# A change to a kernel

A Trainium2 kernel in raw Bass. Each change is traced through the code before it is run; then its result is given, and at the end why.

## The inputs

From the reference program:

~~~python
kernel_name = 'mk_conv_seq_d2_conv_nhwc512_r2_66afb5'
~~~

The reference program's inputs, by name, type and shape:

~~~text
x: float32 [2, 32, 32, 256]
L0_conv_gamma: float32 [256]
L0_conv_beta: float32 [256]
L0_conv_wq: float32 [256, 256]
L0_conv_bq: float32 [256]
L0_conv_wk: float32 [256, 256]
L0_conv_bk: float32 [256]
L0_conv_wv: float32 [256, 256]
L0_conv_bv: float32 [256]
L0_conv_wp: float32 [256, 256]
L0_conv_bp: float32 [256]
L1_conv_gn_gamma: float32 [256]
L1_conv_gn_beta: float32 [256]
L1_conv_wq: float32 [256, 256]
L1_conv_bq: float32 [256]
L1_conv_wk: float32 [256, 256]
L1_conv_bk: float32 [256]
L1_conv_wv: float32 [256, 256]
L1_conv_bv: float32 [256]
L1_conv_wo: float32 [256, 256]
L1_conv_bo: float32 [256]
~~~

## The kernel

This version passes the check below.

~~~python
from contextlib import ExitStack
import concourse.bass as bass
from concourse import mybir
F32 = mybir.dt.float32
F32R = mybir.dt.float32r
ALU = mybir.AluOpType
ACT = mybir.ActivationFunctionType
AX_X = mybir.AxisListType.X
P = 128
GROUPS = 32
EPS = (1e-5, 1e-6)
BANK = 512
VECTORS = ("gamma", "beta", "bv", "bq", "bk", "bp")
WIDE = VECTORS[3:]
def two_attention_layers(nc, x, layers, vectors, out):
    IMAGES, N, C = x.shape
    LAYERS = len(layers)
    UNITS = IMAGES * LAYERS
    KC = C // P
    NB = N // P
    HALVES = N // BANK
    CHUNKS = UNITS * HALVES
    QB = BANK // P
    PER_GROUP = C // GROUPS
    WX = C + 2
    VX = 2 * C + 2
    SCALE = C ** -0.5
    NV = len(VECTORS)
    NR = NB // 2
    TQ = KC * HALVES
    RING = 4
    TILES = 12
    assert C == 256 and N == 1024 and IMAGES == 2 and LAYERS == 2
    x_rows = x.rearrange("b (p k) c -> b p k c", k=NB)
    vectors_of_layer = vectors.rearrange("(a l v) c -> a l v c", a=1, v=NV)
    out_rows = out.rearrange("b (p k) c -> b p k c", k=NB)
    def tile_of(c, kb):
        return (c * NB + kb) % TILES
    ring_order = [("t", 0, h, k) for h in range(HALVES) for k in range(KC)]
    ring_order += [("S", 0, kb) for kb in range(NB)]
    ring_order += [("V", 0, m) for m in range(NB)]
    ring_order += [("S", 1, kb) for kb in range(NB)]
    ring_order += [("O", 0, j) for j in range(2)]
    ring_order += [("t", 1, 0, k) for k in range(KC)]
    for u in range(1, UNITS):
        ring_order += [("V", u, m) for m in range(NB)]
        ring_order += [("S", 2 * u, kb) for kb in range(NB)]
        ring_order += [("t", u, 1, k) for k in range(KC)]
        ring_order += [("S", 2 * u + 1, kb) for kb in range(NB)]
        if u < UNITS - 1:
            ring_order += [("t", u + 1, 0, k) for k in range(KC)]
    ring_order += [("O", CHUNKS - 1, j) for j in range(QB)]
    ring_place = {tile: n for n, tile in enumerate(ring_order)}
    with ExitStack() as ctx:
        def sb(name, shape, dt=F32, stack=ctx):
            return stack.enter_context(nc.sbuf_tensor(name, shape, dt))
        def ps(name):
            return ctx.enter_context(nc.psum_tensor(name, [P, BANK], F32))
        def sem(name):
            return ctx.enter_context(nc.semaphore(name))
        ident = sb("ident", [P, P])
        group_mean = sb("group_mean", [P, P])
        minus_half = sb("minus_half", [P, KC])
        xnat = sb("xnat", [P, IMAGES, NB, C])
        vec_cols = sb("vec_cols", [P, KC, LAYERS * NV])
        A_hi = sb("A_hi", [P, LAYERS, KC, C], F32R)
        A_lo = sb("A_lo", [P, LAYERS, KC, C], F32R)
        Wx_hi = sb("Wx_hi", [P, LAYERS, KC, WX], F32R)
        Wx_lo = sb("Wx_lo", [P, LAYERS, KC, WX], F32R)
        U0, D0, NATT = 0, KC, KC + 1
        att = sb("att", [P, LAYERS, NATT])
        eps = sb("eps", [P, LAYERS])
        out_bias = sb("out_bias", [P, LAYERS, C])
        xraw = sb("xraw", [P, KC, N])
        xn_hi = sb("xn_hi", [P, KC, N], F32R)
        xn_lo = sb("xn_lo", [P, KC, N], F32R)
        t_hi = sb("t_hi", [P, KC, N], F32R)
        t_lo = sb("t_lo", [P, KC, N], F32R)
        V = [sb(f"V{i}", [P, NB, VX], F32R) for i in range(2)]
        w_row = sb("w_row", [P, NB])
        R = sb("R", [P, BANK])
        neg_max = sb("neg_max", [P, QB])
        neg_less = sb("neg_less", [P, QB])
        neg_shift = sb("neg_shift", [P, QB])
        S = sb("S", [P, TILES, BANK])
        row_inv = sb("row_inv", [P, 2])
        bn = sb("bn", [P, KC, NR, 6])
        mv = sb("mv", [P, KC, 2])
        gmean = sb("gmean", [P, KC])
        dev = sb("dev", [P, KC])
        dev2 = sb("dev2", [P, KC])
        var_c = sb("var_c", [P, KC])
        var_e = sb("var_e", [P, KC])
        r0 = sb("r0", [P, KC])
        r0sq = sb("r0sq", [P, KC])
        r_err = sb("r_err", [P, KC])
        rstd = sb("rstd", [P, KC])
        gain = sb("gain", [P, KC])
        gain_mean = sb("gain_mean", [P, KC])
        shift = sb("shift", [P, KC])
        with ExitStack() as early:
            w_raw = {(l, k): sb(f"w_{k}{l}", [P, KC, C], stack=early)
                     for l in range(LAYERS) for k in ("wq", "wk", "wv", "wp")}
            vec_rows = sb("vec_rows", [LAYERS * NV, C], stack=early)
            wide = sb("wide", [P, LAYERS, len(WIDE), C], stack=early)
            wqT = sb("wqT", [P, LAYERS, KC, C], stack=early)
            wkT_bk = sb("wkT_bk", [P, LAYERS, KC, C + 1], stack=early)
            wvT = sb("wvT", [P, LAYERS, KC, C], stack=early)
            products = sb("products", [P, LAYERS, NATT, C], stack=early)
        P_hi = sb("P_hi", [P, TILES, BANK], F32R)
        P_lo = sb("P_lo", [P, TILES, BANK], F32R)
        ring = [ps(f"ring{i}") for i in range(RING)]
        O = [ps(f"O{i}") for i in range(2)]
        X = ps("X")
        Z = ps("Z")
        def bank_of(*tile):
            return ring[ring_place[tile] % RING]
        def output_bank(c, j):
            return bank_of("O", c, j) if ("O", c, j) in ring_place else O[j % 2]
        ld_x = [[sem(f"ld_x{b}_{r}") for r in range(NR)] for b in range(IMAGES)]
        ld_w = {(l, k): sem(f"ld_{k}{l}") for l in range(LAYERS) for k in ("wq", "wk", "wv", "wp")}
        ld_vec = sem("ld_vec")
        ld_wide = [sem(f"ld_wide{l}") for l in range(LAYERS)]
        stored = sem("stored")
        po_const = sem("po_const")
        po_bk = sem("po_bk")
        po_resid = sem("po_resid")
        po_r0 = sem("po_r0")
        po_P = sem("po_P")
        pe_vec = sem("pe_vec")
        pe_wT = sem("pe_wT")
        pe_A = sem("pe_A")
        pe_Wx = sem("pe_Wx")
        pe_ob = sem("pe_ob")
        pe_xT = sem("pe_xT")
        pe_gm = sem("pe_gm")
        pe_gv = sem("pe_gv")
        pe_t = sem("pe_t")
        pe_V = sem("pe_V")
        pe_S = sem("pe_S")
        pe_R = sem("pe_R")
        pe_M = sem("pe_M")
        pe_O = sem("pe_O")
        ac_wT = sem("ac_wT")
        ac_A = sem("ac_A")
        ac_Wx = sem("ac_Wx")
        ac_xT = sem("ac_xT")
        ac_xh = sem("ac_xh")
        ac_t = sem("ac_t")
        ac_V = sem("ac_V")
        ac_S = sem("ac_S")
        ac_P = sem("ac_P")
        dv_const = sem("dv_const")
        dv_vec = sem("dv_vec")
        dv_A = sem("dv_A")
        dv_Wx = sem("dv_Wx")
        dv_ob = sem("dv_ob")
        dv_att = sem("dv_att")
        dv_bn = sem("dv_bn")
        dv_stat = sem("dv_stat")
        dv_xn = sem("dv_xn")
        dv_xl = sem("dv_xl")
        dv_t = sem("dv_t")
        dv_V = sem("dv_V")
        dv_R = sem("dv_R")
        dv_max = sem("dv_max")
        dv_shift = sem("dv_shift")
        dv_D = sem("dv_D")
        dv_inv = sem("dv_inv")
        dv_O = sem("dv_O")
        AGGR, DEV, DEV2, VARC, VARE, R0SQ, RERR, RSTD, GAIN, GMUL, SHIFT = range(1, 12)
        STAT = SHIFT
        def count_R(c, kb):
            return c * (NB - 1) + kb
        block = ctx.enter_context(nc.Block())
        @block.sync
        def _(sp):
            def load_image(b):
                for r in range(NR):
                    sp.dma_start(xnat[:, b, 2 * r:2 * r + 2, :], x_rows[b, :, 2 * r:2 * r + 2, :]
                                 ).then_inc(ld_x[b][r], 16)
            def load_weights(l, names):
                for name in names:
                    sp.dma_start(w_raw[l, name][:], layers[l][name].rearrange("(k p) d -> p k d", p=P)
                                 ).then_inc(ld_w[l, name], 16)
            def load_wide(l):
                at = VECTORS.index(WIDE[0])
                sp.dma_start(wide[:, l], vectors_of_layer[:, l, at:at + len(WIDE), :].to_broadcast([P, len(WIDE), C])
                             ).then_inc(ld_wide[l], 16)
            load_weights(0, ("wq", "wk"))
            load_image(0)
            load_weights(0, ("wv", "wp"))
            load_weights(1, ("wq", "wk"))
            load_wide(0)
            load_weights(1, ("wv", "wp"))
            load_wide(1)
            load_image(1)
            for u in range(UNITS - IMAGES, UNITS):
                for i in range(NB):
                    sp.wait_ge(dv_O, u * NB + i + 1)
                    sp.dma_start(out_rows[u % IMAGES, :, i, :], xnat[:, u % IMAGES, i, :]).then_inc(stored, 16)
            sp.wait_ge(stored, 16 * IMAGES * NB)
        @block.gpsimd
        def _(pool):
            nc.gpsimd.memset(ident[:], 1.0).then_inc(po_const, 1)
            nc.gpsimd.memset(group_mean[:], 1.0 / PER_GROUP).then_inc(po_const, 1)
            pool.wait_ge(po_const, 2)
            nc.gpsimd.affine_select(out=ident[:], in_=ident[:], compare_op=ALU.is_equal, fill=0.0, base=0,
                                    pattern=[[-1, P]], channel_multiplier=1).then_inc(po_const, 1)
            gv = group_mean[:, :].rearrange("p (g j) -> p g j", j=PER_GROUP)
            nc.gpsimd.affine_select(out=gv, in_=gv, compare_op=ALU.is_ge, fill=0.0, base=0,
                                    pattern=[[-PER_GROUP, P // PER_GROUP], [0, PER_GROUP]],
                                    channel_multiplier=1).then_inc(po_const, 1)
            pool.wait_ge(po_const, 4)
            nc.gpsimd.affine_select(out=gv, in_=gv, compare_op=ALU.is_ge, fill=0.0, base=PER_GROUP - 1,
                                    pattern=[[PER_GROUP, P // PER_GROUP], [0, PER_GROUP]],
                                    channel_multiplier=-1).then_inc(po_const, 1)
            def power(v):
                pool.wait_ge(dv_stat, v * STAT + VARE)
                nc.gpsimd.tensor_tensor(r0[:], var_e[:], minus_half[:], ALU.pow).then_inc(po_r0, 1)
            def residual(u, i):
                pool.wait_ge(pe_xT, u * NR + i // 2 + 1)
                rows = xnat[:, u % IMAGES, i, :]
                nc.gpsimd.tensor_tensor(rows, rows, out_bias[:, u // IMAGES, :], ALU.add).then_inc(po_resid, 1)
            def p_low(c, kb):
                pool.wait_ge(ac_P, c * NB + kb + 1)
                tile = tile_of(c, kb)
                nc.gpsimd.tensor_tensor(P_lo[:, tile, :], S[:, tile, :], P_hi[:, tile, :].bitcast(F32), ALU.subtract
                                        ).then_inc(po_P, 1)
            pool.wait_ge(dv_const, 1)
            pool.wait_ge(dv_vec, 1)
            for l in range(LAYERS):
                nc.gpsimd.tensor_copy(wkT_bk[:, l, :, C], vec_cols[:, :, l * NV + VECTORS.index("bk")]
                                      ).then_inc(po_bk, 1)
            power(0)
            pool.wait_ge(dv_ob, 1)
            for u in range(UNITS):
                for i in range(NB):
                    residual(u, i)
                if u == 0:
                    power(1)
                for kb in range(NB):
                    p_low(2 * u, kb)
                if 0 < u < UNITS - 1:
                    power(u + 1)
                for kb in range(NB):
                    p_low(2 * u + 1, kb)
        @block.scalar
        def _(act):
            act.dma_start(vec_rows[:], vectors).then_inc(ld_vec, 16)
            def raw_rows(v, r, bank):
                act.wait_ge(pe_xT, v * NR + r + 1)
                if v:
                    act.wait_ge(dv_xl, v * TQ)
                nc.scalar.copy(xraw[:, :, 2 * r * P:2 * (r + 1) * P], bank[:, :].rearrange("p (k n) -> p k n", k=KC)
                               ).then_inc(ac_xT, 1)
            def weight_transposed(l, n):
                bank, dst = ((O[0], wqT[:, l]), (O[1], wkT_bk[:, l, :, 0:C]), (X, wvT[:, l]))[n]
                act.wait_ge(pe_wT, 3 * l + n + 1)
                nc.scalar.copy(dst, bank[:, :].rearrange("p (k c) -> p k c", k=KC)).then_inc(ac_wT, 1)
            def A_high(l, k):
                bank = (ring if l == 0 else O)[k]
                act.wait_ge(pe_A, KC * l + k + 1)
                nc.scalar.activation(A_hi[:, l, k, :], bank[:, 0:C], ACT.Identity, scale=SCALE)
                nc.scalar.activation(Wx_hi[:, l, k, C:C + 1], bank[:, C:C + 1], ACT.Identity, scale=SCALE
                                     ).then_inc(ac_A, 1)
            def Wx_high(l, k):
                bank = ring[2 + k][:, 0:C] if l == 0 else X[:, k * C:(k + 1) * C]
                act.wait_ge(pe_Wx, KC * l + (k + 1 if l == 0 else KC))
                nc.scalar.copy(Wx_hi[:, l, k, 0:C], bank).then_inc(ac_Wx, 1)
            def xn_high(v, q):
                h, k = divmod(q, KC)
                if v:
                    act.wait_ge(pe_S, v * 2 * NB)
                act.wait_ge(dv_xn, v * TQ + q + 1)
                cols = slice(h * BANK, (h + 1) * BANK)
                nc.scalar.copy(xn_hi[:, k, cols], xraw[:, k, cols]).then_inc(ac_xh, 1)
            weight_transposed(0, 0)
            weight_transposed(0, 1)
            for r in range(NR):
                raw_rows(0, r, ring[2 + r % 2])
                if r == 2:
                    A_high(0, 0)
            A_high(0, 1)
            weight_transposed(0, 2)
            weight_transposed(1, 0)
            weight_transposed(1, 1)
            for k in range(KC):
                Wx_high(0, k)
            weight_transposed(1, 2)
            for q in range(TQ):
                xn_high(0, q)
            A_high(1, 0)
            A_high(1, 1)
            for k in range(KC):
                Wx_high(1, k)
            def t_high(u, h, k):
                act.wait_ge(pe_t, u * TQ + h * KC + k + 1)
                nc.scalar.activation(t_hi[:, k, h * BANK:(h + 1) * BANK], bank_of("t", u, h, k)[:], ACT.Identity,
                                     bias=att[:, u // IMAGES, U0 + k:U0 + k + 1]).then_inc(ac_t, 1)
            def v_high(u, m):
                if u >= 2:
                    act.wait_ge(pe_O, 2 * (u - 1) * QB)
                act.wait_ge(pe_V, u * NB + m + 1)
                nc.scalar.copy(V[u % 2][:, m, 0:C], bank_of("V", u, m)[:, 0:C]).then_inc(ac_V, 1)
            def score_copy(c, kb):
                if c * NB + kb >= TILES:
                    act.wait_ge(po_P, c * NB + kb - TILES + 1)
                act.wait_ge(pe_S, c * NB + kb + 1)
                nc.scalar.copy(S[:, tile_of(c, kb), :], bank_of("S", c, kb)[:]).then_inc(ac_S, 1)
            def exponentials(c, kb):
                if c * NB + kb >= TILES:
                    act.wait_ge(pe_O, ((c * NB + kb - TILES) // NB + 1) * QB)
                act.wait_ge(dv_D, c * NB + kb + 1)
                tile = tile_of(c, kb)
                nc.scalar.activation(P_hi[:, tile, :], S[:, tile, :], ACT.Exp)
                nc.scalar.activation(S[:, tile, :], S[:, tile, :], ACT.Exp).then_inc(ac_P, 1)
            for h in range(HALVES):
                for k in range(KC):
                    t_high(0, h, k)
            for kb in range(NB):
                score_copy(0, kb)
                if kb < NR:
                    raw_rows(1, kb, Z)
            for m in range(NB):
                v_high(0, m)
            for kb in range(NB):
                score_copy(1, kb)
                if kb:
                    exponentials(0, kb - 1)
            for q in range(TQ):
                xn_high(1, q)
            exponentials(0, NB - 1)
            exponentials(1, 0)
            for k in range(KC):
                t_high(1, 0, k)
            for kb in range(1, 4):
                exponentials(1, kb)
            for u in range(1, UNITS):
                before, first, second = 2 * u - 1, 2 * u, 2 * u + 1
                more = u < UNITS - 1
                for m in range(NB):
                    v_high(u, m)
                    if m in (2, 5):
                        exponentials(before, 4 + m // 3)
                for kb in range(NB):
                    score_copy(first, kb)
                    if kb in (0, 2):
                        exponentials(before, 6 + kb // 2)
                    if more and kb in (3, 6):
                        raw_rows(u + 1, kb // 3 - 1, Z)
                t_high(u, 1, 0)
                exponentials(first, 0)
                t_high(u, 1, 1)
                exponentials(first, 1)
                exponentials(first, 2)
                if more:
                    raw_rows(u + 1, 2, Z)
                exponentials(first, 3)
                for kb in range(NB):
                    score_copy(second, kb)
                    if kb == 0 and more:
                        raw_rows(u + 1, 3, Z)
                    if kb in (0, 1, 2, 4):
                        exponentials(first, {0: 4, 1: 5, 2: 6, 4: 7}[kb])
                if more:
                    for q in range(TQ):
                        xn_high(u + 1, q)
                for kb in range(3):
                    exponentials(second, kb)
                if more:
                    for k in range(KC):
                        t_high(u + 1, 0, k)
                exponentials(second, 3)
            for kb in range(4, NB):
                exponentials(CHUNKS - 1, kb)
        @block.vector
        def _(dve):
            nc.vector.memset(minus_half[:], -0.5)
            for v in V:
                nc.vector.memset(v[:, :, C:C + 2].bitcast(F32), 1.0)
            for l in range(LAYERS):
                nc.vector.memset(eps[:, l:l + 1], EPS[l])
                for wx in (Wx_hi, Wx_lo):
                    last = nc.vector.memset(wx[:, l, :, C + 1:WX].bitcast(F32), 0.0)
            last.then_inc(dv_const, 1)
            dve.wait_ge(dv_const, 1)
            def statistics_of(v, r):
                dve.wait_ge(ac_xT, v * NR + r + 1)
                for k in range(KC):
                    last = nc.vector.bn_stats(bn[:, k, r, :], xraw[:, k, 2 * r * P:2 * (r + 1) * P])
                last.then_inc(dv_bn, 1)
            def A_low(l, k):
                bank = (ring if l == 0 else O)[k]
                dve.wait_ge(ac_A, KC * l + k + 1)
                nc.vector.scalar_tensor_tensor(A_lo[:, l, k, :], bank[:, 0:C], SCALE,
                                               A_hi[:, l, k, :].bitcast(F32), ALU.mult, ALU.subtract)
                nc.vector.scalar_tensor_tensor(Wx_lo[:, l, k, C:C + 1], bank[:, C:C + 1], SCALE,
                                               Wx_hi[:, l, k, C:C + 1].bitcast(F32), ALU.mult, ALU.subtract
                                               ).then_inc(dv_A, 1)
            def Wx_low(l, k):
                bank = ring[2 + k][:, 0:C] if l == 0 else X[:, k * C:(k + 1) * C]
                dve.wait_ge(ac_Wx, KC * l + (k + 1 if l == 0 else KC))
                nc.vector.tensor_tensor(Wx_lo[:, l, k, 0:C], bank, Wx_hi[:, l, k, 0:C].bitcast(F32), ALU.subtract
                                        ).then_inc(dv_Wx, 1)
            def attention_vector(l, n):
                bq, bk = (wide[:, l, WIDE.index(name), :] for name in ("bq", "bk"))
                dve.wait_ge(ld_wide[l], 16)
                nc.vector.tensor_tensor_reduce(out=products[:, l, n, :], in0=w_raw[l, "wk"][:, n, :] if n < KC else bk,
                                               in1=bq, scale=SCALE, scalar=0.0, op0=ALU.mult, op1=ALU.add,
                                               accum_out=att[:, l, n:n + 1]).then_inc(dv_att, 1)
            def output_bias(l):
                dve.wait_ge(ld_wide[l], 16)
                dve.wait_ge(pe_ob, LAYERS)
                nc.vector.tensor_tensor(out_bias[:, l, :], Z[:, l * C:(l + 1) * C], wide[:, l, WIDE.index("bp"), :],
                                        ALU.add).then_inc(dv_ob, 1)
            def channel_statistics(v):
                dve.wait_ge(dv_bn, v * NR + NR)
                for k in range(KC):
                    last = nc.vector.bn_aggr(mv[:, k, :], bn[:, k, :, :].rearrange("p b s -> p (b s)"))
                last.then_inc(dv_stat, 1)
            def group_deviation(v):
                at = v * STAT
                dve.wait_ge(pe_gm, v + 1)
                nc.vector.tensor_copy(gmean[:], Z[:, 0:KC])
                dve.wait_ge(dv_stat, at + AGGR)
                nc.vector.tensor_tensor(dev[:], mv[:, :, 0], Z[:, 0:KC], ALU.subtract).then_inc(dv_stat, 1)
                dve.wait_ge(dv_stat, at + DEV)
                nc.vector.tensor_tensor(dev2[:], dev[:], dev[:], ALU.mult).then_inc(dv_stat, 1)
                dve.wait_ge(dv_stat, at + DEV2)
                nc.vector.tensor_tensor(var_c[:], dev2[:], mv[:, :, 1], ALU.add).then_inc(dv_stat, 1)
            def variance(v):
                dve.wait_ge(pe_gv, v + 1)
                nc.vector.tensor_scalar(var_e[:], Z[:, 0:KC], eps[:, v // IMAGES:v // IMAGES + 1], None, ALU.add
                                        ).then_inc(dv_stat, 1)
            def affine_map(v):
                at = v * STAT
                gamma, beta = (vec_cols[:, :, (v // IMAGES) * NV + n] for n in range(2))
                dve.wait_ge(po_r0, v + 1)
                nc.vector.tensor_tensor(r0sq[:], r0[:], r0[:], ALU.mult).then_inc(dv_stat, 1)
                dve.wait_ge(dv_stat, at + R0SQ)
                nc.vector.scalar_tensor_tensor(r_err[:], r0sq[:], -0.5, var_e[:], ALU.mult, ALU.mult
                                               ).then_inc(dv_stat, 1)
                dve.wait_ge(dv_stat, at + RERR)
                nc.vector.scalar_tensor_tensor(rstd[:], r_err[:], 1.5, r0[:], ALU.add, ALU.mult).then_inc(dv_stat, 1)
                dve.wait_ge(dv_stat, at + RSTD)
                nc.vector.tensor_tensor(gain[:], rstd[:], gamma, ALU.mult).then_inc(dv_stat, 1)
                dve.wait_ge(dv_stat, at + GAIN)
                nc.vector.tensor_tensor(gain_mean[:], gain[:], gmean[:], ALU.mult).then_inc(dv_stat, 1)
                dve.wait_ge(dv_stat, at + GMUL)
                nc.vector.tensor_tensor(shift[:], beta, gain_mean[:], ALU.subtract).then_inc(dv_stat, 1)
            def normalise(v):
                dve.wait_ge(dv_stat, v * STAT + SHIFT)
                for q in range(TQ):
                    h, k = divmod(q, KC)
                    cols = slice(h * BANK, (h + 1) * BANK)
                    nc.vector.tensor_scalar(xraw[:, k, cols], xraw[:, k, cols], gain[:, k:k + 1], shift[:, k:k + 1],
                                            ALU.mult, ALU.add).then_inc(dv_xn, 1)
            def xn_low(v, q):
                h, k = divmod(q, KC)
                cols = slice(h * BANK, (h + 1) * BANK)
                dve.wait_ge(ac_xh, v * TQ + q + 1)
                nc.vector.tensor_tensor(xn_lo[:, k, cols], xraw[:, k, cols], xn_hi[:, k, cols].bitcast(F32),
                                        ALU.subtract).then_inc(dv_xl, 1)
            dve.wait_ge(pe_vec, 1)
            nc.vector.tensor_copy(vec_cols[:], X[:, 0:KC * LAYERS * NV].rearrange("p (k r) -> p k r", k=KC)
                                  ).then_inc(dv_vec, 1)
            statistics_of(0, 0)
            statistics_of(0, 1)
            statistics_of(0, 2)
            A_low(0, 0)
            statistics_of(0, 3)
            channel_statistics(0)
            A_low(0, 1)
            attention_vector(0, 0)
            group_deviation(0)
            attention_vector(0, 1)
            variance(0)
            Wx_low(0, 0)
            attention_vector(0, 2)
            affine_map(0)
            normalise(0)
            Wx_low(0, 1)
            for q in range(TQ):
                xn_low(0, q)
            for l in range(LAYERS):
                output_bias(l)
            for n in range(NATT):
                attention_vector(1, n)
            for k in range(KC):
                A_low(1, k)
            for k in range(KC):
                Wx_low(1, k)
            def t_low(u, h, k):
                dve.wait_ge(ac_t, u * TQ + h * KC + k + 1)
                cols = slice(h * BANK, (h + 1) * BANK)
                nc.vector.scalar_tensor_tensor(t_lo[:, k, cols], bank_of("t", u, h, k)[:],
                                               att[:, u // IMAGES, U0 + k:U0 + k + 1],
                                               t_hi[:, k, cols].bitcast(F32), ALU.add, ALU.subtract).then_inc(dv_t, 1)
            def v_low(u, m):
                bank = bank_of("V", u, m)
                dve.wait_ge(ac_V, u * NB + m + 1)
                nc.vector.tensor_tensor(V[u % 2][:, m, C + 2:VX], bank[:, 0:C], V[u % 2][:, m, 0:C].bitcast(F32),
                                        ALU.subtract)
                nc.vector.tensor_scalar(w_row[:, m:m + 1], bank[:, C:C + 1], att[:, u // IMAGES, D0:D0 + 1], None,
                                        ALU.add).then_inc(dv_V, 1)
            def running_max(c, kb):
                dve.wait_ge(ac_S, c * NB + kb + 1)
                if kb > 1:
                    dve.wait_ge(dv_R, count_R(c, kb - 1))
                earlier = R[:] if kb > 1 else S[:, tile_of(c, 0), :]
                nc.vector.tensor_tensor(R[:], bank_of("S", c, kb)[:], earlier, ALU.max).then_inc(dv_R, 1)
            def query_shift(c):
                dve.wait_ge(pe_R, c + 1)
                nc.vector.tensor_reduce(neg_max[:], X[:, :].rearrange("p (j n) -> p j n", j=QB), AX_X, ALU.max,
                                        negate=True).then_inc(dv_max, 1)
                dve.wait_ge(dv_V, c // 2 * NB + (c % 2 + 1) * QB)
                w = w_row[:, (c % 2) * QB:(c % 2 + 1) * QB]
                dve.wait_ge(dv_max, c + 1)
                nc.vector.tensor_tensor(neg_less[:], neg_max[:], w, ALU.subtract).then_inc(dv_shift, 1)
                dve.wait_ge(dv_shift, 2 * c + 1)
                nc.vector.tensor_tensor(neg_shift[:], neg_less[:], w, ALU.add).then_inc(dv_shift, 1)
            def shifted(c, kb):
                dve.wait_ge(pe_M, c + 1)
                tile = S[:, tile_of(c, kb), :]
                nc.vector.tensor_tensor(tile, X[:], tile, ALU.add).then_inc(dv_D, 1)
            def output(c, j):
                n, bank = c * QB + j, output_bank(c, j)
                inv = row_inv[:, n % 2:n % 2 + 1]
                dve.wait_ge(pe_O, n + 1)
                nc.vector.reciprocal(inv, bank[:, C:C + 1]).then_inc(dv_inv, 1)
                dve.wait_ge(po_resid, n + 1)
                dve.wait_ge(dv_inv, n + 1)
                rows = xnat[:, (c // 2) % IMAGES, (c % 2) * QB + j, :]
                nc.vector.scalar_tensor_tensor(rows, bank[:, 0:C], inv, rows, ALU.mult, ALU.add).then_inc(dv_O, 1)
            for h in range(HALVES):
                for k in range(KC):
                    t_low(0, h, k)
            for kb in range(1, NB):
                running_max(0, kb)
                if kb <= NR:
                    statistics_of(1, kb - 1)
                if kb == NR:
                    channel_statistics(1)
            group_deviation(1)
            for m in range(QB):
                v_low(0, m)
            query_shift(0)
            variance(1)
            for m in range(QB, NB):
                v_low(0, m)
            shifted(0, 0)
            affine_map(1)
            shifted(0, 1)
            for kb in range(1, NB):
                running_max(1, kb)
                if kb < NB - 1:
                    shifted(0, kb + 1)
                if kb == 3:
                    normalise(1)
            query_shift(1)
            for q in range(TQ):
                xn_low(1, q)
            for kb in range(3):
                shifted(1, kb)
            for k in range(KC):
                t_low(1, 0, k)
            for j in range(QB):
                output(0, j)
            for kb in range(3, 6):
                shifted(1, kb)
            for u in range(1, UNITS):
                before, first, second = 2 * u - 1, 2 * u, 2 * u + 1
                more = u < UNITS - 1
                for m in range(NB):
                    v_low(u, m)
                    if m in (2, 5):
                        shifted(before, 6 + m // 3)
                for kb in range(1, NB):
                    running_max(first, kb)
                    if more and kb in (3, 6):
                        statistics_of(u + 1, kb // 3 - 1)
                output(before, 0)
                query_shift(first)
                output(before, 1)
                shifted(first, 0)
                t_low(u, 1, 0)
                shifted(first, 1)
                t_low(u, 1, 1)
                shifted(first, 2)
                shifted(first, 3)
                output(before, 2)
                shifted(first, 4)
                if more:
                    statistics_of(u + 1, 2)
                shifted(first, 5)
                output(before, 3)
                shifted(first, 6)
                for kb in range(1, NB):
                    running_max(second, kb)
                    if kb == 1:
                        shifted(first, 7)
                        if more:
                            statistics_of(u + 1, 3)
                            channel_statistics(u + 1)
                    if more and kb == 4:
                        group_deviation(u + 1)
                    if more and kb == 6:
                        variance(u + 1)
                if more:
                    affine_map(u + 1)
                output(first, 0)
                query_shift(second)
                if more:
                    normalise(u + 1)
                    xn_low(u + 1, 0)
                    xn_low(u + 1, 1)
                output(first, 1)
                shifted(second, 0)
                shifted(second, 1)
                if more:
                    xn_low(u + 1, 2)
                    xn_low(u + 1, 3)
                output(first, 2)
                shifted(second, 2)
                if more:
                    t_low(u + 1, 0, 0)
                shifted(second, 3)
                if more:
                    t_low(u + 1, 0, 1)
                output(first, 3)
                shifted(second, 4)
                shifted(second, 5)
            shifted(CHUNKS - 1, 6)
            shifted(CHUNKS - 1, 7)
            for j in range(QB):
                output(CHUNKS - 1, j)
        @block.tensor
        def _(pe):
            def transpose_weight(l, n):
                name, bank = (("wq", O[0]), ("wk", O[1]), ("wv", X))[n]
                pe.wait_ge(ld_w[l, name], 16)
                if l:
                    pe.wait_ge(ac_wT, n + 1)
                elif name == "wv":
                    pe.wait_ge(dv_vec, 1)
                for kd in range(KC):
                    for kc in range(KC):
                        last = nc.tensor.transpose(bank[:, kd * C + kc * P:kd * C + (kc + 1) * P],
                                                   w_raw[l, name][:, kc, kd * P:(kd + 1) * P], ident[:])
                last.then_inc(pe_wT, 1)
            def A_product(l, mc):
                bank = (ring if l == 0 else O)[mc]
                pe.wait_ge(ac_wT, 3 * l + 2)
                pe.wait_ge(po_bk, l + 1)
                for kd in range(KC):
                    last = nc.tensor.matmul(bank[:, 0:C + 1], wqT[:, l, kd, mc * P:(mc + 1) * P],
                                            wkT_bk[:, l, kd, :], start=(kd == 0), stop=(kd == KC - 1))
                last.then_inc(pe_A, 1)
            def Wx_product(l, mc):
                pe.wait_ge(ac_wT, 3 * l + 3)
                pe.wait_ge(ld_w[l, "wp"], 16)
                if l == 0:
                    pe.wait_ge(ac_xT, NR - KC + mc + 1)
                bank = ring[2 + mc][:, 0:C] if l == 0 else X[:, mc * C:(mc + 1) * C]
                for kd in range(KC):
                    last = nc.tensor.matmul(bank, wvT[:, l, kd, mc * P:(mc + 1) * P],
                                            w_raw[l, "wp"][:, kd, :], start=(kd == 0), stop=(kd == KC - 1))
                last.then_inc(pe_Wx, 1)
            def output_bias(l):
                pe.wait_ge(ld_w[l, "wp"], 16)
                r = l * NV + VECTORS.index("bv")
                for kd in range(KC):
                    last = nc.tensor.matmul(Z[:, l * C:(l + 1) * C], vec_cols[:, kd, r:r + 1].to_broadcast([P, P]),
                                            w_raw[l, "wp"][:, kd, :], start=(kd == 0), stop=(kd == KC - 1))
                last.then_inc(pe_ob, 1)
            def transpose_rows(bank, v, r):
                for k in range(KC):
                    for i in range(2):
                        last = nc.tensor.transpose(bank[:, (2 * k + i) * P:(2 * k + i + 1) * P],
                                                   xnat[:, v % IMAGES, 2 * r + i, k * P:(k + 1) * P], ident[:])
                last.then_inc(pe_xT, 1)
            def mean_of_groups(v):
                pe.wait_ge(ac_xT, v * NR + NR)
                pe.wait_ge(dv_stat, v * STAT + AGGR)
                nc.tensor.matmul(Z[:, 0:KC], group_mean[:], mv[:, :, 0], start=True, stop=True).then_inc(pe_gm, 1)
            def variance_of_groups(v):
                pe.wait_ge(dv_stat, v * STAT + VARC)
                nc.tensor.matmul(Z[:, 0:KC], group_mean[:], var_c[:], start=True, stop=True).then_inc(pe_gv, 1)
            pe.wait_ge(po_const, 5)
            transpose_weight(0, 0)
            pe.wait_ge(ld_vec, 16)
            for k in range(KC):
                last = nc.tensor.transpose(X[:, k * LAYERS * NV:(k + 1) * LAYERS * NV],
                                           vec_rows[:, k * P:(k + 1) * P], ident[0:LAYERS * NV, 0:LAYERS * NV])
            last.then_inc(pe_vec, 1)
            transpose_weight(0, 1)
            for r in range(NR):
                pe.wait_ge(ld_x[0][r], 16)
                if r >= 2:
                    pe.wait_ge(ac_xT, r - 1)
                transpose_rows(ring[2 + r % 2], 0, r)
                if r == 2:
                    A_product(0, 0)
            A_product(0, 1)
            transpose_weight(0, 2)
            transpose_weight(1, 0)
            transpose_weight(1, 1)
            mean_of_groups(0)
            Wx_product(0, 0)
            variance_of_groups(0)
            Wx_product(0, 1)
            transpose_weight(1, 2)
            pe.wait_ge(dv_stat, VARE)
            for l in range(LAYERS):
                output_bias(l)
            for mc in range(KC):
                A_product(1, mc)
            pe.wait_ge(ac_wT, 6)
            for mc in range(KC):
                Wx_product(1, mc)
            def wait_for_bank(*tile):
                n = ring_place[tile] - RING
                if n < 0:
                    return
                kind, *at = ring_order[n]
                if kind == "t":
                    pe.wait_ge(dv_t, at[0] * TQ + at[1] * KC + at[2] + 1)
                elif kind == "V":
                    pe.wait_ge(dv_V, at[0] * NB + at[1] + 1)
                elif kind == "O":
                    pe.wait_ge(dv_O, at[0] * QB + at[1] + 1)
                elif at[1] == 0:
                    pe.wait_ge(ac_S, at[0] * NB + 1)
                else:
                    pe.wait_ge(dv_R, count_R(*at))
            def t_product(u, h, k):
                l = u // IMAGES
                if k == 0:
                    pe.wait_ge(dv_xl, u * TQ + (h + 1) * KC)
                wait_for_bank("t", u, h, k)
                bank = bank_of("t", u, h, k)
                cols = slice(h * BANK, (h + 1) * BANK)
                mine = slice(k * P, (k + 1) * P)
                for kc in range(KC):
                    nc.tensor.matmul(bank[:], A_lo[:, l, kc, mine], xn_hi[:, kc, cols], start=(kc == 0), stop=False)
                    nc.tensor.matmul(bank[:], A_hi[:, l, kc, mine], xn_lo[:, kc, cols], start=False, stop=False)
                    last = nc.tensor.matmul(bank[:], A_hi[:, l, kc, mine], xn_hi[:, kc, cols],
                                            start=False, stop=(kc == KC - 1))
                last.then_inc(pe_t, 1)
            def values(u, m):
                l = u // IMAGES
                wait_for_bank("V", u, m)
                pe.wait_ge(dv_xl, u * TQ + (m // QB + 1) * KC)
                bank = bank_of("V", u, m)[:, 0:WX]
                rows = slice(m * P, (m + 1) * P)
                for kc in range(KC):
                    nc.tensor.matmul(bank, xn_lo[:, kc, rows], Wx_hi[:, l, kc, :], start=(kc == 0), stop=False)
                    nc.tensor.matmul(bank, xn_hi[:, kc, rows], Wx_lo[:, l, kc, :], start=False, stop=False)
                    last = nc.tensor.matmul(bank, xn_hi[:, kc, rows], Wx_hi[:, l, kc, :],
                                            start=False, stop=(kc == KC - 1))
                last.then_inc(pe_V, 1)
            def scores(c, kb):
                u, h = divmod(c, 2)
                pe.wait_ge(dv_t, u * TQ + (h + 1) * KC)
                wait_for_bank("S", c, kb)
                bank = bank_of("S", c, kb)
                keys = slice(kb * P, (kb + 1) * P)
                cols = slice(h * BANK, (h + 1) * BANK)
                for kc in range(KC):
                    nc.tensor.matmul(bank[:], xn_lo[:, kc, keys], t_hi[:, kc, cols], start=(kc == 0), stop=False)
                    nc.tensor.matmul(bank[:], xn_hi[:, kc, keys], t_lo[:, kc, cols], start=False, stop=False)
                    last = nc.tensor.matmul(bank[:], xn_hi[:, kc, keys], t_hi[:, kc, cols],
                                            start=False, stop=(kc == KC - 1))
                last.then_inc(pe_S, 1)
            def next_rows(v, r):
                if r == 0:
                    pe.wait_ge(dv_stat, (v - 1) * STAT + VARE)
                    pe.wait_ge(dv_ob, LAYERS)
                else:
                    pe.wait_ge(ac_xT, v * NR + r)
                if v < IMAGES:
                    pe.wait_ge(ld_x[v][r], 16)
                else:
                    pe.wait_ge(dv_O, (v - IMAGES) * NB + 2 * r + 2)
                transpose_rows(Z, v, r)
            def maxima_by_query(c):
                pe.wait_ge(dv_R, count_R(c, NB - 1))
                if c:
                    pe.wait_ge(dv_D, c * NB)
                else:
                    pe.wait_ge(dv_Wx, LAYERS * KC)
                for j in range(QB):
                    last = nc.tensor.transpose(X[:, j * P:(j + 1) * P], R[:, j * P:(j + 1) * P], ident[:])
                last.then_inc(pe_R, 1)
            def shift_to_all(c):
                pe.wait_ge(dv_shift, 2 * c + 2)
                for j in range(QB):
                    last = nc.tensor.transpose(X[:, j * P:(j + 1) * P], neg_shift[:, j:j + 1].to_broadcast([P, P]),
                                               ident[:])
                last.then_inc(pe_M, 1)
            def attend(c, j, kb):
                v, tile, mine = V[(c // 2) % 2], tile_of(c, kb), slice(j * P, (j + 1) * P)
                bank = output_bank(c, j)
                nc.tensor.matmul(bank[:, 0:C + 2], P_hi[:, tile, mine], v[:, kb, 0:C + 2], start=(kb == 0), stop=False)
                nc.tensor.matmul(bank[:, 0:C], P_hi[:, tile, mine], v[:, kb, C + 2:VX], start=False, stop=False)
                last = nc.tensor.matmul(bank[:, 0:C + 2], P_lo[:, tile, mine], v[:, kb, 0:C + 2],
                                        start=False, stop=(kb == NB - 1))
                if kb == NB - 1:
                    last.then_inc(pe_O, 1)
            def wait_for_output_bank(c, j):
                if ("O", c, j) in ring_place:
                    wait_for_bank("O", c, j)
                elif c:
                    pe.wait_ge(dv_O, c * QB + j - 1)
                else:
                    pe.wait_ge(dv_A, LAYERS * KC)
            def attention(c, following, before_third, before_last):
                pe.wait_ge(po_P, (c + 1) * NB)
                for j in range(QB):
                    wait_for_output_bank(c, j)
                    for kb in range(NB):
                        attend(c, j, kb)
                    if j == 0:
                        maxima_by_query(following)
                    if j == 1:
                        shift_to_all(following)
                        before_third()
                    if j == 2:
                        before_last()
            def attention_by_keys(c, kb):
                pe.wait_ge(po_P, c * NB + kb + 1)
                for j in range(QB):
                    if kb == 0:
                        wait_for_output_bank(c, j)
                    attend(c, j, kb)
            for h in range(HALVES):
                for k in range(KC):
                    t_product(0, h, k)
            for kb in range(NB):
                scores(0, kb)
                if kb < NR:
                    next_rows(1, kb)
                if kb == 6:
                    mean_of_groups(1)
            for m in range(NB):
                values(0, m)
                if m == 3:
                    maxima_by_query(0)
                    variance_of_groups(1)
                if m == 6:
                    shift_to_all(0)
            for kb in range(NB):
                scores(1, kb)
            for kb in range(NB):
                attention_by_keys(0, kb)
                if kb == 1:
                    maxima_by_query(1)
                if kb == 3:
                    shift_to_all(1)
                if kb == 6:
                    for k in range(KC):
                        t_product(1, 0, k)
            for u in range(1, UNITS):
                before, first, second = 2 * u - 1, 2 * u, 2 * u + 1
                more = u < UNITS - 1
                def second_half():
                    for k in range(KC):
                        t_product(u, 1, k)
                def third_rows():
                    if more:
                        next_rows(u + 1, 2)
                def next_first_half():
                    if more:
                        for k in range(KC):
                            t_product(u + 1, 0, k)
                for m in range(NB):
                    values(u, m)
                for kb in range(NB):
                    scores(first, kb)
                    if more and kb in (2, 5):
                        next_rows(u + 1, kb // 3)
                attention(before, first, second_half, third_rows)
                for kb in range(NB):
                    scores(second, kb)
                    if kb == 0 and more:
                        next_rows(u + 1, 3)
                    if more and kb == 3:
                        mean_of_groups(u + 1)
                    if more and kb == 5:
                        variance_of_groups(u + 1)
                attention(first, second, lambda: None, next_first_half)
            for kb in range(NB):
                attention_by_keys(CHUNKS - 1, kb)
_L0 = {"gamma": "L0_conv_gamma", "beta": "L0_conv_beta", "wq": "L0_conv_wq", "bq": "L0_conv_bq", "wk": "L0_conv_wk",
       "bk": "L0_conv_bk", "wv": "L0_conv_wv", "bv": "L0_conv_bv", "wp": "L0_conv_wp", "bp": "L0_conv_bp"}
_L1 = {"gamma": "L1_conv_gn_gamma", "beta": "L1_conv_gn_beta", "wq": "L1_conv_wq", "bq": "L1_conv_bq",
       "wk": "L1_conv_wk", "bk": "L1_conv_bk", "wv": "L1_conv_wv", "bv": "L1_conv_bv", "wp": "L1_conv_wo",
       "bp": "L1_conv_bo"}
def kernel(**inputs):
    import numpy as _np
    import concourse.bacc as _bacc
    from concourse import mybir as _mybir
    from concourse.bass_utils import run_bass_kernel_spmd as _run
    nc = _bacc.Bacc("TRN2", target_bir_lowering=False, num_devices=1)
    arrays = {}
    def dram(name, a):
        a = _np.ascontiguousarray(a)
        arrays[f"in_{name}"] = a
        return nc.dram_tensor(f"in_{name}", a.shape, _mybir.dt.from_np(a.dtype), kind="ExternalInput").ap()
    x = dram("x", inputs["x"])
    layers = [{k: dram(names[k], inputs[names[k]]) for k in ("wq", "wk", "wv", "wp")} for names in (_L0, _L1)]
    vectors = dram("vectors", _np.stack([inputs[names[k]] for names in (_L0, _L1) for k in VECTORS]))
    out = nc.dram_tensor("out_0", inputs["x"].shape, _mybir.dt.float32, kind="ExternalOutput").ap()
    two_attention_layers(nc, x.rearrange("b h w c -> b (h w) c"), layers, vectors,
                         out.rearrange("b h w c -> b (h w) c"))
    r = _run(nc, [arrays], core_ids=[0])
    return r.results[0]["out_0"]
~~~

## The check

Each version is built for the chip and then run in the instruction-level simulator with its race detector on. The run must end, and the outputs must be finite and agree with the reference within bounds. A version can fail by a data race, a semaphore race, a deadlock, NaN or inf, wrong values, a read of memory that it has not written, or a refusal by the build. The simulator fills memory that was never written with NaN and refuses most reads of bytes that still belong to an earlier tile.

## Change 1, to the kernel above

~~~diff
--- before.py
+++ after.py
@@ -145,6 +145,7 @@
         ac_A = sem("ac_A")
         ac_Wx = sem("ac_Wx")
         ac_xT = sem("ac_xT")
+        ac_xn = sem("ac_xn")
         ac_xh = sem("ac_xh")
         ac_t = sem("ac_t")
         ac_V = sem("ac_V")
@@ -268,11 +269,20 @@
                 bank = ring[2 + k][:, 0:C] if l == 0 else X[:, k * C:(k + 1) * C]
                 act.wait_ge(pe_Wx, KC * l + (k + 1 if l == 0 else KC))
                 nc.scalar.copy(Wx_hi[:, l, k, 0:C], bank).then_inc(ac_Wx, 1)
+            def normalise(v, q):
+                h, k = divmod(q, KC)
+                act.wait_ge(dv_stat, v * STAT + SHIFT)
+                cols = slice(h * BANK, (h + 1) * BANK)
+                nc.scalar.activation(xraw[:, k, cols], xraw[:, k, cols], ACT.Identity, bias=shift[:, k:k + 1],
+                                     scale=gain[:, k:k + 1]).then_inc(ac_xn, 1)
             def xn_high(v, q):
                 h, k = divmod(q, KC)
                 if v:
                     act.wait_ge(pe_S, v * 2 * NB)
-                act.wait_ge(dv_xn, v * TQ + q + 1)
+                if v == 1:
+                    act.wait_ge(ac_xn, q + 1)
+                else:
+                    act.wait_ge(dv_xn, (v - (v > 1)) * TQ + q + 1)
                 cols = slice(h * BANK, (h + 1) * BANK)
                 nc.scalar.copy(xn_hi[:, k, cols], xraw[:, k, cols]).then_inc(ac_xh, 1)
             weight_transposed(0, 0)
@@ -328,14 +338,18 @@
                 score_copy(1, kb)
                 if kb:
                     exponentials(0, kb - 1)
+            exponentials(0, NB - 1)
             for q in range(TQ):
-                xn_high(1, q)
-            exponentials(0, NB - 1)
-            exponentials(1, 0)
+                normalise(1, q)
+                if q:
+                    xn_high(1, q - 1)
+                if q == 2:
+                    exponentials(1, 0)
+            xn_high(1, TQ - 1)
+            for kb in range(1, 4):
+                exponentials(1, kb)
             for k in range(KC):
                 t_high(1, 0, k)
-            for kb in range(1, 4):
-                exponentials(1, kb)
             for u in range(1, UNITS):
                 before, first, second = 2 * u - 1, 2 * u, 2 * u + 1
                 more = u < UNITS - 1
@@ -543,11 +557,11 @@
                 if kb == NR:
                     channel_statistics(1)
             group_deviation(1)
-            for m in range(QB):
+            for m in range(3):
                 v_low(0, m)
             query_shift(0)
             variance(1)
-            for m in range(QB, NB):
+            for m in range(3, NB):
                 v_low(0, m)
             shifted(0, 0)
             affine_map(1)
@@ -556,18 +570,20 @@
                 running_max(1, kb)
                 if kb < NB - 1:
                     shifted(0, kb + 1)
-                if kb == 3:
-                    normalise(1)
             query_shift(1)
-            for q in range(TQ):
+            for q in range(2):
                 xn_low(1, q)
-            for kb in range(3):
+            for kb in range(2):
                 shifted(1, kb)
-            for k in range(KC):
-                t_low(1, 0, k)
+            for q in range(2, TQ):
+                xn_low(1, q)
+            for kb in range(2, 4):
+                shifted(1, kb)
             for j in range(QB):
                 output(0, j)
-            for kb in range(3, 6):
+                if j in (1, 3):
+                    t_low(1, 0, j // 2)
+            for kb in range(4, 6):
                 shifted(1, kb)
             for u in range(1, UNITS):
                 before, first, second = 2 * u - 1, 2 * u, 2 * u + 1
@@ -603,9 +619,9 @@
                         if more:
                             statistics_of(u + 1, 3)
                             channel_statistics(u + 1)
-                    if more and kb == 4:
+                    if more and kb == 5:
                         group_deviation(u + 1)
-                    if more and kb == 6:
+                    if more and kb == 7:
                         variance(u + 1)
                 if more:
                     affine_map(u + 1)
@@ -845,10 +861,10 @@
                     mean_of_groups(1)
             for m in range(NB):
                 values(0, m)
-                if m == 3:
+                if m == 2:
                     maxima_by_query(0)
                     variance_of_groups(1)
-                if m == 6:
+                if m == 5:
                     shift_to_all(0)
             for kb in range(NB):
                 scores(1, kb)
@@ -858,9 +874,8 @@
                     maxima_by_query(1)
                 if kb == 3:
                     shift_to_all(1)
-                if kb == 6:
-                    for k in range(KC):
-                        t_product(1, 0, k)
+            for k in range(KC):
+                t_product(1, 0, k)
             for u in range(1, UNITS):
                 before, first, second = 2 * u - 1, 2 * u, 2 * u + 1
                 more = u < UNITS - 1
@@ -885,9 +900,9 @@
                     scores(second, kb)
                     if kb == 0 and more:
                         next_rows(u + 1, 3)
-                    if more and kb == 3:
+                    if more and kb == 4:
                         mean_of_groups(u + 1)
-                    if more and kb == 5:
+                    if more and kb == 6:
                         variance_of_groups(u + 1)
                 attention(first, second, lambda: None, next_first_half)
             for kb in range(NB):
~~~

### Trace

Step 1. Hunks in order.
- New semaphore `ac_xn`.
- ACT gains `normalise(v, q)`: reads and writes `xraw` in place, reads `gain` and `shift`, waits `dv_stat`, increments `ac_xn`. `xn_high` waits on `ac_xn` for v == 1, and otherwise on `dv_xn` with a new offset.
- ACT order in the opening: `exponentials(0, 7)` comes first, then normalise and xn_high interleaved, with `exponentials(1, 0)` at q == 2, then `exponentials(1, 1..3)`, then `t_high(1, 0, k)`.
- DVE: three `v_low(0, m)` instead of four stand before `query_shift(0)`; touches `w_row`, `dv_V`.
- DVE: `normalise(1)` is dropped; the `xn_low`, `shifted`, `t_low`, `output` order is changed.
- DVE: `group_deviation(u + 1)` moves to kb 5, `variance` to kb 7.
- PE: `maxima_by_query(0)` and `variance_of_groups(1)` move to m == 2, `shift_to_all(0)` to m == 5; `t_product(1, 0, k)` moves after the attention loop; group matmuls move to kb 4 and 6.

Step 2. The new ACT operand. `nc.scalar.activation(xraw..., ACT.Identity, bias=shift[:, k:k + 1], scale=gain[:, k:k + 1])` takes fp32 SBUF tensors and two [P, 1] pointers. The Trainium skill's ScalarE page says an ACTIVATE computes func(scale * in + bias), with scale and bias as immediates or per-partition pointers, so the form is legal. The bytes of `gain` and `shift` are written by `affine_map(1)` on DVE; the wait is `dv_stat >= v * STAT + SHIFT` = 11 + 11 = 22. SHIFT is the last count of the chain, and the chain waits GAIN and GMUL before it, so both operands are complete at 22.

Step 3. Is `xraw` for image 1 free to be overwritten by ACT? Its DVE readers are `statistics_of(1, r)`, which increment `dv_bn`; `channel_statistics(1)` waits `dv_bn` at 8 before the chain that leads to 22. Its writers are the ACT copies of `raw_rows(1, kb, Z)`, counted by `ac_xT`, which `statistics_of` waits on. The order is carried by 22.

Step 4. The counts of `dv_xn`. DVE calls `normalise` for v = 0, 2, 3, so the increments are 4 each: 4, 8, 12. `xn_high` waits `(v - (v > 1)) * TQ + q + 1`: v = 0 gives 1..4, v = 2 gives 5..8, v = 3 gives 9..12. They agree. For v == 1 the wait `ac_xn >= q + 1` is met by ACT's own earlier instruction, since normalise(1, q) stands before xn_high(1, q) in the loop (xn_high(1, q - 1) follows normalise(1, q), and q = 3 follows the loop). No self-wait there.

Step 5. The moved `v_low` calls. The new DVE lines are:
`for m in range(3): v_low(0, m)`, `query_shift(0)`, `variance(1)`, `for m in range(3, NB): v_low(0, m)`.
How does `query_shift(0)` depend on `v_low`? Its body, untouched by the diff, has
`dve.wait_ge(dv_V, c // 2 * NB + (c % 2 + 1) * QB)`.
With BANK = 512 and P = 128, QB = 4. For c = 0 the value is 0 * 8 + 1 * 4 = 4. It then reads `w = w_row[:, 0:4]`, the columns that v_low(0, 0) to v_low(0, 3) write.

Step 6. What is `dv_V` at that point? Each `v_low` increments by 1 on its last instruction, `.then_inc(dv_V, 1)`. Before `query_shift(0)` the DVE stream holds v_low(0, 0), v_low(0, 1), v_low(0, 2): the semaphore can reach 3. Is there another source? `dv_V` occurs in the declaration, in `v_low`, in `query_shift` and in PE's `wait_for_bank`, which only waits. No other engine increments it. The fourth increment is v_low(0, 3), which stands after `query_shift(0)` and `variance(1)` in the same DVE program.

Step 7. Can DVE get past the wait by reordering? The Trainium skill's TensorE and PSUM pages call the VectorE queue strict FIFO, with reordering only on PE for LDWEIGHTS. The kernel is raw, with each engine's stream in code order, so v_low(0, 3) cannot run ahead of the wait. The wait needs 4 and the stream that would supply it is behind it.

Step 8. Does DVE certainly reach this wait? PE runs values(0, 0..2), then `maxima_by_query(0)` at m == 2, waiting `dv_R >= 7` (given by running_max(0, 1..7) earlier on DVE) and `dv_Wx >= 4` (given earlier). V tiles occupy ring places 12, 13, 14, whose predecessors by four are S(0, 4), S(0, 5), S(0, 6), released by `dv_R` 4, 5, 6. ACT's v_high(0, 0..2) follows the score copies and gives `ac_V` 3. So v_low(0, 0..2) run, `pe_R` reaches 1, `neg_max` is reduced and `dv_max` becomes 1, and DVE sits at `dv_V >= 4`.

Step 9. What then stops elsewhere? PE continues with `variance_of_groups(1)` (`dv_stat` VARC, already given by `group_deviation(1)`), values(0, 3), values(0, 4) and values(0, 5); place 16 is V(0, 4), and its predecessor is V(0, 0), released by `dv_V >= 1`; place 17 needs `dv_V` 2. At m == 5 `shift_to_all(0)` waits `dv_shift >= 2`, which query_shift never gives. ACT stops in v_high(0, 6), lacking `pe_V` 7. GpSimd waits on `ac_P`. Every engine is held, and the only release is behind DVE's own wait.

Step 10. The remaining places, briefly. Later `query_shift(1)` needs `dv_V >= 8`, and all eight v_low(0, m) come before it. PE's moved t_product(1, 0, k) comes after all of attention_by_keys(0, kb); `ring_order` puts O(0, 0), O(0, 1) before t(1, 0, k), which still matches. ACT's exponentials(1, 3) ahead of t_high needs `dv_D` 12, and DVE now has shifted(1, 2) and shifted(1, 3) before output(0, 0) and t_low. Since exponentials(1, 0) has c * NB + kb = 8 < 12, only kb = 4 onward waits `pe_O`. None of these is reached in the run.

Step 11. Could another fault precede? Everything before `query_shift(0)` on all engines is as in the passing version, apart from PE's moves at m == 2, whose X bank access is ordered by `dv_Wx` and whose Z access by VARC, after `gmean` and `dev` have read Z. No race is visible there. The stuck wait is certain on every schedule, so the forecast is a run that does not end: DVE waits for `dv_V` 4 with 3 as the largest value possible.

Verdict before the run: it deadlocks (chance of passing: 2 in 100).

### Result

The version deadlocked.

~~~text
DeadlockException: Deadlock detected!
simulate(): machine quiescent with 37 timeline(s) still parked — deadlock:
  core 0 I-1149: parked on SemWait { wait: SyncWait { sync_type: semaphore, id: 160, ant_name: Some("dv_V"), wait_mode: sem_ge_imm, wait_value: Some(4), wait_reg: None }, receive_overhead_ns: 11 }
  core 0 I-136: parked on SemWait { wait: SyncWait { sync_type: semaphore, id: 156, ant_name: Some("dv_stat"), wait_mode: sem_ge_imm, wait_value: Some(16), wait_reg: None }, receive_overhead_ns: 35 }
  core 0 I-2147: parked on SemWait { wait: SyncWait { sync_type: semaphore, id: 163, ant_name: Some("dv_shift"), wait_mode: sem_ge_imm, wait_value: Some(2), wait_reg: None }, receive_overhead_ns: 29 }
[cut]
~~~

## Trying a fix

Steps 5 to 7 found this fault: the first parked wait is on `dv_V` for 4, in `query_shift(0)`, with three `v_low` calls before it. The `dv_shift` wait for 2 is `shift_to_all(0)`, behind it. The repair moves `v_low(0, 3)` ahead again, since `w` needs its column.

~~~diff
--- before.py
+++ after.py
@@ -558,9 +558,9 @@
                     channel_statistics(1)
             group_deviation(1)
-            for m in range(3):
+            for m in range(QB):
                 v_low(0, m)
             query_shift(0)
             variance(1)
-            for m in range(3, NB):
+            for m in range(QB, NB):
                 v_low(0, m)
             shifted(0, 0)
~~~

Four increments of `dv_V` now precede its wait. PE needs nothing from `query_shift(0)` before `values(0, 3)`: its early maxima need `dv_R` 7, and `shift_to_all(0)` stands after m == 5, so no circle remains. The risk is a second fault behind this one, in the ACT normalisation or the later reordering. Their counts match: `ac_xn` 1 to 4, `dv_xn` 5 to 12, `dv_D` 12 before `t_low(1, 0, 0)`. A pass is likely. Chance of passing: 92 in 100.

The patched version passed the check.

The run confirms that four `v_low(0, m)` calls clear the `dv_V` wait and that no second fault shows; the patched version was not run on a chip. The patch cures the fault. It gives up the early place of `query_shift(0)` on DVE: its reduction again follows `v_low(0, 3)`. Calling `v_low(0, 3)` inside it, between the reduction and the `dv_V` wait, would keep the reduction early; that was not run. No run tested any of the other hunks by itself.

## Why change 1 failed

The rule comes from the code: a wait cannot be met by an increment placed later in its own engine's stream. Before the change, `for m in range(QB):` put exactly the four increments that `query_shift(0)` counts ahead of its wait. A chip would hang too (not run), since the Trainium skill's page on debugging hangs names an unsatisfiable set of semaphore waits as a cause of hangs, and its TensorE page calls the VectorE queue strict FIFO.

The trace in hindsight. The forecast of a deadlock was right, and steps 5 and 6 decided it.

Step 9 is false where it says "GpSimd waits on `ac_P`". For u = 0 the Pool program runs the residuals and then `power(1)`, before any `p_low`. `power(1)` waits `dv_stat` >= 11 + 5 = 16, and `variance(1)`, which leads to that count, is behind `query_shift(0)`. GpSimd therefore stops at `power(1)`, and the printed wait value of 16 is likely its own. The conclusion that every engine is held still stands.

Step 4 is false where it says "No self-wait there". ACT does wait on its own semaphore, `ac_xn`, but the increment that meets the wait stands earlier in its stream, so the wait is harmless, as the step's other sentences say.

The trace named no second fault. The patched version keeps the new ACT `normalise`, the `dv_xn` counts and the moved PE calls, so what steps 2, 4 and 10 concluded of them held in the simulator.

To carry over. When a loop of producers is split around a consumer on the same engine, recount the increments that stand before the consumer's wait, including a wait inside a helper that the diff does not show.
